# A change to a kernel

A Trainium2 kernel in raw Bass. Each change is traced through the code before it is run; then its result is given, and at the end why.

## The inputs

From the reference program:

~~~python
kernel_name = 'mk_flamingo_gated_d2_seqx_r8_5d1c3a'
~~~

The reference program's inputs, by name, type and shape:

~~~text
x: float32 [64, 64, 256]
ctx_2048: float32 [64, 64, 256]
g_xattn: float32 [2]
g_ffn: float32 [2]
L0_xattn_Wq: float32 [256, 256]
L0_xattn_bq: float32 [256]
L0_xattn_Wk: float32 [256, 256]
L0_xattn_bk: float32 [256]
L0_xattn_Wv: float32 [256, 256]
L0_xattn_bv: float32 [256]
L0_xattn_Wo: float32 [256, 256]
L0_xattn_bo: float32 [256]
L0_ffn_gate_w: float32 [16, 256]
L0_ffn_gate_b: float32 [16]
L0_ffn_w1: float32 [16, 176, 256]
L0_ffn_b1: float32 [16, 176]
L0_ffn_w2: float32 [16, 256, 176]
L0_ffn_b2: float32 [16, 256]
L0_ffn_w3: float32 [16, 176, 256]
L0_ffn_b3: float32 [16, 176]
L0_ffn_ws1: float32 [352, 256]
L0_ffn_bs1: float32 [352]
L0_ffn_ws2: float32 [256, 352]
L0_ffn_bs2: float32 [256]
L0_ffn_ws3: float32 [352, 256]
L0_ffn_bs3: float32 [352]
L1_xattn_w: float32 [256]
L1_xattn_u: float32 [256]
L1_ffn_gate_weight: float32 [64, 256]
L1_ffn_gate_up_weights: float32 [64, 256, 192]
L1_ffn_down_weights: float32 [64, 96, 256]
~~~

## The kernel

This version passes the check below. Parts that the changes do not touch are left out, as marked.

~~~python
from contextlib import ExitStack
import concourse.bass as bass
from concourse import mybir
F32 = mybir.dt.float32
BF16 = mybir.dt.bfloat16
I32 = mybir.dt.int32
U32 = mybir.dt.uint32
ALU = mybir.AluOpType
ACT = mybir.ActivationFunctionType
AX = mybir.AxisListType.X
P = 128
D = 256
KC = D // P
NTOK = 64 * 64
NT = NTOK // P
GT = 4
GS = GT * P
NG = NTOK // GS
HEADS = 16
HD = D // HEADS
TB = P // HD
NN = GS // TB
BR = P // HEADS
BC = NN // BR
SEQ = 64
GB = GS // SEQ
# ... lines 27 to 31 left out
TD = 16
YB = 8
HB = 4
NB = TD // HB
# ... lines 36 to 39 left out
RS = NB
SUM_ROOM = 8
# ... lines 42 to 48 stand in the diff
        self.MH = hidden // chunks
        self.tiles = -(-(NTOK * top // P + experts - 1) // TD) * TD
# ... lines 51 to 56 left out
def flamingo(nc, x, ctxT, gates, wqkvT, bqkv, woT, bo, gate0T, gate0b, exp0, exp0b, sh1T, sh3T, sh2T, shb, bs2,
             wkv_w, wkv_u, gate1T, exp1, out):
    qkv_d = nc.dram_tensor("qkv_d", (NG, 3, D, GS), F32).ap()
    o_d = nc.dram_tensor("o_d", (NG, D, GS), F32).ap()
    x_d = nc.dram_tensor("x_d", (P, NT * D), F32).ap()
    xs_d = {L.name: nc.dram_tensor(f"xs_{L.name}", (L.tiles * P, RW), F32).ap() for L in (L0, L1)}
    void_d = nc.dram_tensor("void_d", (VE * P, RW), F32).ap()
    y_d = {L.name: nc.dram_tensor(f"y_{L.name}", (NTOK * CHOICES + VE * P, D), F32).ap() for L in (L0, L1)}
    ctx = ExitStack()
    with ctx:
# ... lines 67 to 72 left out
        def sem(name):
            return ctx.enter_context(nc.semaphore(name))
# ... lines 75 to 80 stand in the diff
        before = sb("before", [P, P], BF16)
        tgate = sb("tgate", [P, 4])
        stats = sb("stats", [P, NT, 6])
        mean = sb("mean", [P, NT])
        rstd = sb("rstd", [P, NT])
        mean_v = sb("mean_v", [P, NT])
# ... lines 87 to 96 left out
        ps = ctx.enter_context(nc.psum_tensor("ps", [P, 8, 512], F32))
        with ExitStack() as st:
            s_ = sb_in(st)
            k_diag = [s_(f"k_diag{s}", [P, TB, HEADS, NN]) for s in range(2)]
            k_end = nc.sbuf_base
# ... lines 102 to 115 stand in the diff
            n_x = s_("n_x", [P, 2, GT, D])
            a_w = s_("a_w", [P, 3 * KC, D])
# ... lines 118 to 125 stand in the diff
                ge=s_("r_ge", [P, GT, E]), s=s_("r_s", [P, GT, E]), m=s_("r_m", [P, GT, E], BF16),
                t1=s_("r_t1", [P, GT]), t2=s_("r_t2", [P, GT]), val=s_("r_val", [P, GT, CHOICES]),
# ... lines 128 to 135 left out
        with ExitStack() as st:
            s_ = sb_in(st)
            s_("h_x", [P, NB, HB, RW])
# ... lines 139 to 143 left out
            d_o = s_("d_o", [P, 2, KC, GS])
# ... lines 145 to 151 left out
            e_sg = s_("e_sg", [P, 2, GS])
            e_h = s_("e_h", [P, 3, GS])
            g0_end = nc.sbuf_base
            assert g0_end <= k_end
        with ExitStack() as st:
            s_ = sb_in(st)
            s_("h_x", [P, NB, HB, RW])
            r_l["b"] = routing(s_, L1.E)
            e_g1 = s_("e_g1", [P, KC, L1.E])
            g1_end = nc.sbuf_base
        with ExitStack() as st:
            s_ = sb_in(st)
            h_x = s_("h_x", [P, NB, HB, RW])
            h_ix = s_("h_ix", [P, NB * HB], I32)
            h_oh = s_("h_oh", [P, HB, CH1])
            h_mw = s_("h_mw", [P, HB, 2, CH1])
            h_sum = s_("h_sum", [P, NB, HB, 2])
# ... lines 169 to 172 left out
            with ExitStack() as st1:
# ... lines 174 to 176 left out
                if nc.sbuf_base < g1_end:
                    s1("gap1", [P, (g1_end - nc.sbuf_base) // 4])
                w1_base = nc.sbuf_base
                w_all1 = s1("w_all1", [P, L1.E * L1.W])
                in_front = (nc.sbuf_top - big - w1_base) // (L1.W * 4)
# ... lines 182 to 184 left out
            if nc.sbuf_base < g0_end:
                s_("gap", [P, (g0_end - nc.sbuf_base) // 4])
            w_all0 = s_("w_all0", [P, L0.E * L0.W])
            assert nc.sbuf_base <= nc.sbuf_top - big, (nc.sbuf_base, nc.sbuf_top - big)
        with ExitStack() as st:
            s_ = sb_in(st)
            s_("h_x", [P, NB, HB, RW])
            s_("routing", [P, (g1_end - nc.sbuf_base) // 4])
# ... lines 193 to 196 left out
            w_v = s_("w_v", [P, 2, KC, GS])
# ... lines 198 to 210 left out
            w_end = nc.sbuf_base
            k_a = s_("k_a", [P, GT, L0.K * D])
            assert nc.sbuf_base <= nc.sbuf_top - big, (nc.sbuf_base, nc.sbuf_top - big)
        with ExitStack() as st:
            s_ = sb_in(st)
            s_("h_x", [P, NB, HB, RW])
            c_a = s_("c_a", [P, GT, CHOICES * D])
            c_x = s_("c_x", [P, GT, D])
            assert nc.sbuf_base <= nc.sbuf_top - big
        free_first = -(-(w_end - w1_base) // (L1.W * 4))
        weight_parts = [(free_first, in_front), (0, free_first), (in_front, L1.E)]
        stage_done = sem("stage_done")
        spacer = sem("spacer")
        in_sem = sem("in_sem")
        in_count = [0]
        x_in = [sem(f"x_in{q}") for q in range(4)]
        const_ready = sem("const_ready")
        tanh_done = sem("tanh_done")
        var_ready = sem("var_ready")
        std_ready = sem("std_ready")
        xn_ready = sem("xn_ready")
# ... lines 232 to 240 stand in the diff
        sc_done = sem("sc_done")
        sub_done = sem("sub_done")
# ... lines 243 to 248 left out
        ot_ready = sem("ot_ready")
        o_st = [sem(f"o_st{s}") for s in range(2)]
        o_in = [sem(f"o_in{s}") for s in range(2)]
        op_done = sem("op_done")
# ... lines 253 to 259 stand in the diff
        front_free = sem("front_free")
        g_var = sem("g_var")
# ... lines 262 to 278 left out
        lay = {}
        for L in (L0, L1):
# ... lines 281 to 287 stand in the diff
                u_done=sem(f"u_done{n}"),
                b_done=sem(f"b_done{n}"),
# ... lines 290 to 315 left out
        wk_in = sem("wk_in")
        wk_var = sem("wk_var")
        wk_std = sem("wk_std")
        wk_xn = sem("wk_xn")
        wk_tr = sem("wk_tr")
# ... lines 321 to 327 stand in the diff
        void_in = sem("void_in")
        void1_st = sem("void1_st")
        block = ctx.enter_context(nc.Block())
        stages = ["A", "B", "G0", "H0", "M", "H1", "I1"]
# ... lines 332 to 355 left out
                room[j] = room.get(j, 0) + 1
        halves = [h_x[:, NB - 1].rearrange("p j c -> p (j c)")[:, 0:CHOICES // 2 * D], s_b[:]]
# ... lines 358 to 367 stand in the diff
                sp.dma_start(dst, src).then_inc(in_sem, 16)
# ... lines 369 to 389 stand in the diff
                for t in range(TB):
                    rows = slice(HD * t, HD * t + HD)
                    sp.dma_start(k_diag[s][rows, t], qk_v[bass.ds(g, 1), 0, t].rearrange("a d h n -> (a d) h n"))\
                      .then_inc(kq_in[s], 16)
# ... lines 394 to 400 stand in the diff
                q_load(g, s)
            def v_load(g):
                for t in range(TB):
# ... lines 404 to 416 stand in the diff
            kq_load(2, 0)
            sp.wait_ge(pv_done, 1)
# ... lines 419 to 421 left out
            with sp.Fori(1, NG // 2 - 1) as b:
# ... lines 423 to 430 left out
            def attended(g):
                sp.wait_ge(o_st[g % 2], 16 * (g // 2 + 2))
# ... lines 433 to 444 left out
            sp.dma_start(e_b[:], shb).then_inc(shared_in, 16)
            sp.dma_start(e_bs2[:], bs2.partition_broadcast(P)).then_inc(shared_in, 16)
# ... lines 447 to 452 stand in the diff
                e = 4 * (g - 2)
                if e < L0.E:
# ... lines 455 to 458 left out
            end_stage(sp, "G0")
# ... lines 460 to 486 left out
            def slots(L):
                q = lay[L.name]
                nb = NB_OF[L.name]
                rows = xs_d[L.name].rearrange("(n p) c -> p n c", p=P)
# ... lines 491 to 495 left out
                for m in range(max(n, max(load_at, default=0) + 1)):
                    if m < n:
# ... lines 498 to 500 left out
                        sp.dma_start(h_x[:, m % nb], rows[:, m * HB:(m + 1) * HB, :]).then_inc(q["x_in"][m % nb], 16)
                    if L is L0 and nb <= m < nb + L1.tiles // VT:
# ... lines 503 to 506 left out
            sp.wait_ge(void1_st, 16 * (L1.tiles // VT))
            end_stage(sp, "H0")
            y_of = of_tokens(L0)
            def context_in(g):
                if g >= 2:
                    sp.wait_ge(wk_vu, g - 1)
                sp.dma_start(w_v[:, g % 2], ctx_v[g]).then_inc(wk_v[g % 2], 16)
            def residual_out(g):
                sp.wait_ge(wk_yu, g + 1)
                cols = slice(g * GT * D, (g + 1) * GT * D)
# ... lines 517 to 523 stand in the diff
            for g in range(NG):
                if g:
# ... lines 526 to 536 left out
            end_stage(sp, "M")
            slots(L1)
            end_stage(sp, "H1")
# ... lines 540 to 549 left out
            end_stage(sp, "I1")
        n_load = {"A": 3, "H0": 4}
        w_count = {"a": L0.E // 4, "b": L0.E // 4 + sum(-(-(e1 - e0) // WB) for e0, e1 in weight_parts)}
        @block.gpsimd
        def _(pool):
            pool.memset(ones[:], 1.0)
            pool.memset(ones_h[:], 1.0)
            voids = k_diag[0][:].rearrange("p t h n -> p (t h n)")[:, 0:VE * RW].rearrange("p (n c) -> p n c", c=RW)
# ... lines 558 to 560 left out
            pool.affine_select(out=ident[:], in_=ones[:], pattern=[[-1, P]], compare_op=ALU.is_equal, fill=0.0,
# ... lines 562 to 570 left out
            count(voids[:, :, RW - 1], [[P, VE]], base=NTOK * CHOICES, step=1)
            for L in (L0, L1):
                for k in range(4):
                    pool.memset(place[L.name][:, k:k + 1], float(1 << L.bits * k))
# ... lines 575 to 584 stand in the diff
            def voids_in(first, last):
                for i in range(first, last):
                    pool.dma_start(default_rows[i], default_tiles).then_inc(void0_st, 16)
                    pool.wait_ge(void0_st, 16 * i + 16)
            n_void = L0.tiles // VT
            voids_in(0, n_void // 3)
            end_stage(pool, "A")
# ... lines 592 to 602 left out
            def dispatch(L):
                q = lay[L.name]
                for g in range(NG):
                    pool.wait_ge(g_slot, done[L.name] + g + 1)
                    for j in range(GT):
                        for k in range(L.K):
                            pool.indirect_dma_start(
                                xs_d[L.name], bass.IndirectOffsetOnAxis(ap=slot_of[:, g * GT + j, k:k + 1], axis=0),
                                h_x[:, g % NB, j, :], None).then_inc(q["row_st"][g % NB], 16)
            def dispatched(L):
                for s in range(NB):
                    pool.wait_ge(lay[L.name]["row_st"][s], 16 * GT * L.K * (NG // NB))
            def experts(L):
                q = lay[L.name]
                def body(b):
                    for s in range(TD):
                        i = TD * b + s
                        pool.wait_ge(q["y_done"], i + YB + 1)
                        pool.sem_inc(spacer, 1)
                        pool.indirect_dma_start(
                            y_d[L.name], bass.IndirectOffsetOnAxis(ap=h_ix[:, s:s + 1], axis=0),
# ... lines 624 to 630 left out
            end_stage(pool, "B")
            dispatch(L0)
            dispatched(L0)
            end_stage(pool, "G0")
            experts(L0)
            end_stage(pool, "H0")
# ... lines 637 to 646 left out
            end_stage(pool, "M")
            experts(L1)
            end_stage(pool, "H1")
# ... lines 650 to 685 stand in the diff
                        m = pe.matmul(ps[32 * (e // 2):32 * (e // 2) + 32, bank + c // 4, (c % 4) * P:(c % 4 + 1) * P],
                                      stationary(BR * c + e, HEADS * (1 - e % 2)), moving(BR * c + e),
                                      start=(e % 2 == 0), stop=(e % 2 == 1))
                return m
            def scores_of(g, s, b, used=True):
# ... lines 691 to 697 stand in the diff
                pe.wait_ge(o_done, g + 1)
                pe.wait_ge(ot_ready, g + 1)
                for c in range(BC):
                    m = pe.transpose(ps[:, 6 + c // 4, (c % 4) * P:(c % 4 + 1) * P],
                                     o_nm[:, c * P:(c + 1) * P], ident[:])
                m.then_inc(ot_done, 1)
            def results_of(g, back):
# ... lines 705 to 708 left out
                block_products(4, lambda n, z0: pT_pad[:, n, z0:z0 + 2 * HEADS],
                               lambda n: v_diag[:, :, :, n].rearrange("p t d -> p (t d)"))\
                    .then_inc(pv_done, 1)
            def exponentials_back(g, s):
                pe.wait_ge(exp_done, g + 1)
                for c in range(BC):
                    m = pe.transpose(ps[:, 2 + c // 4, (c % 4) * P:(c % 4 + 1) * P],
# ... lines 716 to 722 stand in the diff
            exponentials_back(1, 1)
            with pe.Fori(1, NG // 2) as b:
# ... lines 725 to 740 left out
            def turned(L, g):
                pe.wait_ge(g_norm, done[L.name] + g + 1)
                for j in range(GT):
                    for c in range(KC):
                        m = pe.transpose(ps[:, turn_bank[L.name] + c, j * P:(j + 1) * P], h_x[:, g % NB, j, c * P:(c + 1) * P],
                                         ident[:])
# ... lines 747 to 765 left out
            def experts_of_tiles(L, nth):
                pe.wait_ge(tiles_done, nth)
# ... lines 768 to 821 left out
            def experts(L, w_all):
                q = lay[L.name]
                h1 = L.H // L.NC
                def tr(i, s, b):
                    nb = NB_OF[L.name]
                    if s % HB == 0:
                        pe.wait_ge(q["x_in"][i // HB % nb], 16 * (i // HB // nb) + 16)
# ... lines 829 to 832 left out
                def up(i, s, e):
                    pe.wait_ge(q["t_ready"], i + 3)
                    for c in range(KC):
                        m = pe.matmul(ps[:, 2 + s % 2, 0:2 * L.H], h_xT[:, s % 2, c, :],
                                      w_all[:, bass.ds(e * L.W + c * 2 * L.H, 2 * L.H)],
                                      start=(c == 0), stop=(c == KC - 1))
                    m.then_inc(q["u_done"], 1)
                def turn(i, s):
                    pe.wait_ge(q["h_done"], i + 3)
                    for j in range(L.NC):
                        m = pe.transpose(ps[0:h1, 4 + s % 2, j * P:(j + 1) * P],
                                         h_h[:, s % 2, j * h1:(j + 1) * h1], ident[:])
                    m.then_inc(q["ht_done"], 1)
                def down(i, s, e):
                    pe.wait_ge(q["ht_ready"], i + 3)
                    pe.wait_ge(q["y_done"], i + YB - 1)
                    for j in range(L.NC):
                        w = h1 + (1 if L.bias and j == 0 else 0)
                        m = pe.matmul(ps[:, 6 + s % 2, 0:D], h_hT[0:w, s % 2, j, :],
                                      w_all[0:w, bass.ds(e * L.W + L.up0 + j * D, D)],
# ... lines 853 to 882 left out
            end_stage(pe, "H0")
            def last_choices_summed():
                pe.wait_ge(k_in, 16)
                for h in range(2):
                    for k in range(L0.K):
                        m = pe.matmul(ps[:, h, :], ident[:], k_a[:, 2 * h:2 * h + 2, k * D:(k + 1) * D],
                                      start=(k == 0), stop=(k == L0.K - 1))
                m.then_inc(k_done, 1)
            def differences(g, c):
# ... lines 892 to 894 left out
                for v, (a, b) in enumerate(((o_prev, o_now), (key, o_now), (o_prev, largest), (key, largest))):
# ... lines 896 to 898 left out
                    pe.matmul(ps[:, spread[n % 3], :], ident[:], a, start=True, stop=False)
                    pe.matmul(ps[:, spread[n % 3], :], minus[:], b, start=False, stop=True).then_inc(wk_less, 1)
            def keys_turned(g):
                pe.wait_ge(wk_xn, g + 1)
                for j in range(GT):
                    for c in range(KC):
                        m = pe.transpose(ps[:, 4 + c, j * P:(j + 1) * P], w_n1[:, j, c * P:(c + 1) * P], ident[:])
                m.then_inc(wk_tr, 1)
            def states_back(g):
# ... lines 908 to 910 left out
                for j in range(GT):
                    for c in range(KC):
                        m = pe.transpose(ps[:, j // 2, (j % 2) * D + c * P:(j % 2) * D + c * P + P],
# ... lines 914 to 920 stand in the diff
                if g < NG:
                    differences(g, 0)
                    differences(g, 1)
                if g:
                    turned(L1, g - 1)
                    logits(L1, g - 1, e_g1)
# ... lines 927 to 933 left out
            end_stage(pe, "M")
            experts(L1, w_all1)
            end_stage(pe, "H1")
# ... lines 937 to 975 stand in the diff
                act.wait_ge(sub_done, g + 1)
                act.activation(probs[:, s], probs[:, s], ACT.Exp).then_inc(exp_done, 1)
            def exponentials_out(g):
                act.wait_ge(pt_done, g + 1)
                act.copy(pT_pad[:, :, HEADS:2 * HEADS],
                         ps[:, 2:4, :].rearrange("p a (n h) -> p (a n) h", h=HEADS)).then_inc(pt_ready, 1)
            def results_out(g, s, b):
                act.wait_ge(ot_done, g + 1)
                act.wait_ge(o_st[s], 16 * b + 16)
                act.copy(oT[:, s].rearrange("p h n -> p n h"),
                         ps[:, 6:8, :].rearrange("p a (n h) -> p (a n) h", h=HEADS)).then_inc(ot_ready, 1)
                act.wait_ge(ot_ready, g + 2)
                act.dma_start(ost_v[bass.ds(g, 1)].rearrange("a p h n -> (a p) h n"), oT[:, s])\
                   .then_inc(o_st[s], 16)
# ... lines 990 to 992 left out
            with act.Fori(1, NG // 2) as b:
# ... lines 994 to 997 left out
            def deviations(L, g):
                act.wait_ge(g_var, done[L.name] + g + 1)
                part = slice(g * GT, g * GT + GT)
                act.activation(rstd[:, part], mean_v[:, part], ACT.Sqrt).then_inc(g_std, 1)
            def turned(L, g):
                act.wait_ge(g_tr, done[L.name] + g + 1)
                for c in range(KC):
                    m = act.copy(e_xT[:, g % 2, c, :], ps[:, turn_bank[L.name] + c, :])
# ... lines 1006 to 1010 left out
            def shared_gate(g, q):
# ... lines 1012 to 1015 left out
                act.activation(e_sg[0:w, n % 2, :], ps[0:w, 4 + 2 * (n % 2), :], ACT.Silu, bias=e_b[0:w, q:q + 1])\
# ... lines 1017 to 1022 left out
            end_stage(act, "B")
# ... lines 1024 to 1036 left out
            end_stage(act, "G0")
            def experts(L):
                q = lay[L.name]
                h1 = L.H // L.NC
                def tr(i, s):
                    act.wait_ge(q["t_done"], i + 3)
                    act.wait_ge(q["u_done"], i + 1)
                    act.copy(h_xT[:, s % 2].rearrange("p c n -> p (c n)"), ps[:, s % 2, 0:D])\
                       .then_inc(q["t_ready"], 1)
                def gate(i, s):
                    if L.bias:
# ... lines 1048 to 1051 left out
                    src = h_gu[:, s % 2, 0:L.H] if L.bias else ps[:, 2 + s % 2, 0:L.H]
                    act.activation(h_sg[:, s % 2, 0:L.H], src, ACT.Silu).then_inc(q["s_done"], 1)
                def turn(i, s):
                    act.wait_ge(q["ht_done"], i + 3)
                    act.wait_ge(q["d_done"], i + 1)
                    act.copy(h_hT[0:h1, s % 2, 0:L.NC, :].rearrange("p j n -> p (j n)"),
# ... lines 1058 to 1086 left out
            end_stage(act, "H0")
            def key_deviations(n, part):
                act.wait_ge(wk_var, n)
                act.activation(rstd[:, part], mean_v[:, part], ACT.Sqrt).then_inc(wk_std, 1)
            def scaled(g, dst):
                for j in range(GT):
                    t = g * GT + j
                    m = act.activation(dst[:, j, 0:D], x_res[:, t, :], ACT.Identity, bias=mean[:, t:t + 1],
                                       scale=rstd[:, t:t + 1])
# ... lines 1096 to 1101 left out
            def rows_normalised(g):
                act.wait_ge(g_scale, g + 1)
                scaled(g, h_x[:, g % NB]).then_inc(g_norm, 1)
            def keys_turned(g):
                act.wait_ge(wk_tr, g + 1)
                for c in range(KC):
                    m = act.copy(w_k[:, c, :, 1:SEQ + 1], ps[:, 4 + c, :].rearrange("p (b t) -> p b t", t=SEQ))
                m.then_inc(wk_k, 1)
            def decays(g, c):
                outs = (w_a2[:, c, :, 1:SEQ + 1], w_e2[:, c, :, 1:SEQ + 1], w_ex[:, c, 0], w_ex[:, c, 1])
                shifts = (w_wu[:, c:c + 1], None, None, w_wu[:, KC + c:KC + c + 1])
                for v in range(4):
                    n = 4 * (2 * g + c) + v
                    src = ps[:, spread[n % 3], :].rearrange("p (b t) -> p b t", t=SEQ)
                    act.wait_ge(wk_less, n + 1)
                    if shifts[v] is None:
                        act.activation(outs[v], src, ACT.Exp).then_inc(wk_exp, 1)
                    else:
                        act.activation(outs[v], src, ACT.Exp, bias=shifts[v]).then_inc(wk_exp, 1)
            key_deviations(1, slice(0, NT - GT))
# ... lines 1122 to 1128 stand in the diff
                    decays(g, 1)
                if g:
# ... lines 1131 to 1134 left out
                if g == 1:
                    key_deviations(2, slice(NT - GT, NT))
# ... lines 1137 to 1139 left out
            end_stage(act, "M")
            experts(L1)
            end_stage(act, "H1")
            end_stage(act, "I1")
        @block.vector
        def _(dve):
            dve.sem_inc(sh_h, 2)
            for L in (L0, L1):
                dve.sem_inc(lay[L.name]["h_done"], 2)
                dve.sem_inc(lay[L.name]["y_done"], YB)
            def group_stats(g):
                for j in range(GT):
                    t = g * GT + j
                    dve.bn_stats(stats[:, bass.ds(t, 1), :].rearrange("p a k -> p (a k)"),
                                 x_res[:, bass.ds(t, 1), :].rearrange("p a d -> p (a d)"))
            def moments(nth, have_stats=False):
                if not have_stats:
                    with dve.Fori(0, NG) as g:
# ... lines 1158 to 1161 left out
                dve.tensor_tensor(mean_v[:], stats[:, :, 2], stats[:, :, 5], ALU.add)
                dve.drain()
                dve.tensor_scalar(mean[:], mean[:], 0.5, None, ALU.mult)
                dve.tensor_scalar(mean_v[:], mean_v[:], 1.0 / D, EPS, ALU.mult, ALU.add)
                dve.tensor_tensor(tmp_t[:], tmp_t[:], tmp_t[:], ALU.mult)
                dve.drain()
                dve.scalar_tensor_tensor(mean_v[:], tmp_t[:], 0.25, mean_v[:], ALU.mult, ALU.add)\
                   .then_inc(var_ready, 1)
                dve.wait_ge(std_ready, nth)
                dve.reciprocal(rstd[:], rstd[:])
                dve.drain()
            def normed(dst, t):
# ... lines 1174 to 1197 stand in the diff
            def less_maxima(g, s, used):
                dve.wait_ge(sc_done, g + 1)
# ... lines 1200 to 1203 left out
                dve.tensor_tensor(probs[:, s].rearrange("p (n g) -> p n g", g=HEADS), by_key,
                                  smax[:].unsqueeze(2).to_broadcast([P, BC * TB, HEADS]), ALU.subtract)\
                   .then_inc(sub_done, 1)
            def their_sums(g, s):
                dve.wait_ge(exp_done, g + 1)
                dve.reduce_sum(rsum[:, s], probs[:, s].rearrange("p (n g) -> p n g", g=HEADS), AX)
# ... lines 1210 to 1226 left out
            with dve.Fori(1, NG // 2) as b:
# ... lines 1228 to 1231 left out
            def tiles_of(g, ap):
                return ap[:, bass.ds(g * GT, GT), :]
            def group_of(g, ap):
                return tiles_of(g, ap).rearrange("p t d -> p (t d)")
            def moments_of(g, ready=None):
                for t in range(g * GT, g * GT + GT):
                    dve.bn_stats(stats[:, t, :], x_res[:, t, :])
                moments_from_stats(slice(g * GT, g * GT + GT), ready)
            def moments_from_stats(part, ready):
                dve.drain()
                dve.tensor_tensor(tmp_t[:, part], stats[:, part, 1], stats[:, part, 4], ALU.subtract)
                dve.tensor_tensor(mean_v[:, part], stats[:, part, 2], stats[:, part, 5], ALU.add)
# ... lines 1244 to 1246 left out
                dve.tensor_scalar(mean_v[:, part], mean_v[:, part], 1.0 / D, EPS, ALU.mult, ALU.add)
                dve.tensor_scalar(mean[:, part], mean[:, part], 0.5, None, ALU.mult)
                dve.drain()
                dve.scalar_tensor_tensor(mean_v[:, part], tmp_t[:, part], 0.25, mean_v[:, part], ALU.mult, ALU.add)\
                   .then_inc(ready or g_var, 1)
            def normalised_rows(L, g):
                q = lay[L.name]
                part = slice(g * GT, g * GT + GT)
                if g >= NB:
                    dve.wait_ge(q["row_st"][g % NB], 16 * GT * L.K * (g // NB))
                dve.tensor_copy(h_x[:, g % NB, :, RW - CH1 - 1:RW], tail[:, part, :])
                dve.wait_ge(g_std, done[L.name] + g + 1)
                dve.reciprocal(rstd[:, part], rstd[:, part])
                dve.drain()
                for j in range(GT):
                    t = g * GT + j
                    m = dve.tensor_scalar(h_x[:, g % NB, j, 0:D], x_res[:, t, :], mean[:, t:t + 1], rstd[:, t:t + 1],
# ... lines 1264 to 1345 left out
                dve.tensor_scalar(r["on"][:], r["new"][:], 0.0, None, ALU.is_gt)
# ... lines 1347 to 1356 left out
                dve.tensor_tensor(r["on"][:], r["on"][:], r["d"][:], ALU.mult)
# ... lines 1358 to 1370 left out
            def tiles_of_experts(L, nth):
# ... lines 1372 to 1379 left out
                dve.wait_ge(tiles_sum, nth)
# ... lines 1381 to 1463 left out
            def experts(L):
                q = lay[L.name]
                nb = NB_OF[L.name]
                def compare(i):
                    slot = i // HB % nb
                    dve.wait_ge(q["x_in"][slot], 16 * (i // HB // nb) + 16)
# ... lines 1470 to 1483 left out
                def hidden(i, s, e):
                    if L.bias:
                        dve.wait_ge(q["u_done"], i + 3)
                        dve.tensor_tensor(h_gu[:, s % 2, :], ps[:, 2 + s % 2, 0:2 * L.H],
                                          w_bias[:, bass.ds(e * 2 * L.H, 2 * L.H)], ALU.add).then_inc(q["b_done"], 1)
# ... lines 1489 to 1491 left out
                    src = h_gu[:, s % 2, L.H:2 * L.H] if L.bias else ps[:, 2 + s % 2, L.H:2 * L.H]
# ... lines 1493 to 1496 left out
                def result(i, s, used):
                    if used is not None:
                        dve.wait_ge(q["y_st"][s % YB], 16 * used)
                        dve.sem_inc(spacer, 1)
# ... lines 1501 to 1588 left out
            moments_from_stats(slice(0, NT - GT), wk_var)
            end_stage(dve, "H0")
# ... lines 1591 to 1597 left out
            def scale_of(part):
                dve.reciprocal(rstd[:, part], rstd[:, part])
                dve.drain()
                return dve.scalar_tensor_tensor(mean[:, part], mean[:, part], -1.0, rstd[:, part], ALU.mult, ALU.mult)
# ... lines 1602 to 1604 left out
            def row_scales(g):
                part = slice(g * GT, g * GT + GT)
                if g >= NB:
                    dve.wait_ge(lay["b"]["row_st"][g % NB], 16 * GT * L1.K * (g // NB))
                dve.tensor_copy(h_x[:, g % NB, :, RW - CH1 - 1:RW], tail[:, part, :])
# ... lines 1610 to 1652 left out
            def residual(g):
                dve.wait_ge(wk_yt, g + 1)
                dve.scalar_tensor_tensor(group_of(g, x_res), ps[:, 0:2, :].rearrange("p a n -> p (a n)"),
                                         tgate[:, 1:2], group_of(g, x_res), ALU.mult, ALU.add).then_inc(wk_yu, 1)
                dve.drain()
# ... lines 1658 to 1664 stand in the diff
            dve.drain()
# ... lines 1666 to 1669 left out
            for g in range(NG + 1):
# ... lines 1671 to 1686 left out
                if g == 2:
                    key_scales(2, slice(NT - GT, NT))
# ... lines 1689 to 1699 left out
            end_stage(dve, "M")
            experts(L1)
            end_stage(dve, "H1")
# ... lines 1703 to 1712 left out
            end_stage(dve, "I1")
def kernel(**inputs):
# ... lines 1715 to 1737 left out
    feeds = dict(
        x=a["x"].reshape(NTOK, D),
        ctxT=np.ascontiguousarray(a["ctx_2048"].reshape(NTOK, D).T),
# ... lines 1741 to 1747 left out
        gate1T=a["L1_ffn_gate_weight"].T, exp1=exp1,
# ... lines 1749 to 1759 left out
~~~

## The check

Each version is built for the chip and then run in the instruction-level simulator with its race detector on. The run must end, and the outputs must be finite and agree with the reference within bounds. A version can fail by a data race, a semaphore race, a deadlock, NaN or inf, wrong values, a read of memory that it has not written, or a refusal by the build. The simulator fills memory that was never written with NaN and refuses most reads of bytes that still belong to an earlier tile.

## Change 1, to the kernel above

~~~diff
--- before.py
+++ after.py
@@ -42,7 +42,7 @@
 NB_OF = {"a": NB, "b": NB - 1}
 ROUND = 12582912.0
 VT = YB
-VE = 16
+VE = VT
 class Layer:
     def __init__(self, name, experts, top, hidden, chunks, bias):
         self.name, self.E, self.K, self.H, self.NC, self.bias = name, experts, top, hidden, chunks, bias
@@ -75,6 +75,8 @@
         sb = sb_in(ctx)
         big = NT * D * 4
         x_res = nc.alloc_sbuf_tensor_at("x_res", [P, NT, D], F32, offset=nc.sbuf_top - big)
+        q_room = 3 * HEADS * NN * 4
+        q_first = nc.alloc_sbuf_tensor_at("q_pad0", [P, 3 * HEADS, NN], F32, offset=nc.sbuf_top - big - q_room)
         ident = sb("ident", [P, P])
         ones = sb("ones", [P, P])
         ones_h = sb("ones_h", [P, P], BF16)
@@ -102,14 +104,14 @@
             v_diag = s_("v_diag", [P, TB, HD, NN])
             bo_row = s_("bo_row", [P, D])
             a_base = nc.sbuf_base
-            q_pad = s_("q_pad", [P, 2, 3 * HEADS, NN])
+            q_pad = [q_first, s_("q_pad1", [P, 3 * HEADS, NN])]
             probs = s_("probs", [P, 2, BC * P])
             pT_pad = s_("pT_pad", [P, NN, 3 * HEADS])
             o_nm = s_("o_nm", [P, BC * P])
             oT = s_("oT", [P, 2, HEADS, NN])
             smax = s_("smax", [P, BC * TB])
             rsum = s_("rsum", [P, 2, BC * TB])
-            assert nc.sbuf_base <= nc.sbuf_top - big
+            assert nc.sbuf_base <= nc.sbuf_top - big - q_room
         with ExitStack() as st:
             s_ = sb_in(st)
             s_("diagonals", [P, (a_base - nc.sbuf_base) // 4])
@@ -118,8 +120,9 @@
             a_b = s_("a_b", [P, 3 * KC])
             a_ctx = s_("a_ctx", [P, 2, KC, GS])
             a_xT = s_("a_xT", [P, 2, KC, GS])
-            a_out = s_("a_out", [P, 2, 3 * KC, GS])
-            assert nc.sbuf_base <= nc.sbuf_top - big
+            a_kv = s_("a_kv", [P, 2, 2 * KC, GS])
+            a_q = s_("a_q", [P, KC, GS])
+            assert nc.sbuf_base <= nc.sbuf_top - big - q_room, (nc.sbuf_base, nc.sbuf_top - big - q_room)
         def routing(s_, E):
             r = dict(
                 p=s_("r_p", [P, GT, E]), by=s_("r_by", [P, GT, E]), hot=s_("r_hot", [P, GT, E]),
@@ -232,9 +235,12 @@
         tr_done = sem("tr_done")
         xT_ready = sem("xT_ready")
         ctx_in = [sem(f"ctx_in{s}") for s in range(2)]
-        proj_done = sem("proj_done")
-        proj_out = sem("proj_out")
-        qkv_st = [sem(f"qkv_st{s}") for s in range(2)]
+        kv_done = sem("kv_done")
+        kv_out = sem("kv_out")
+        kv_st = [sem(f"kv_st{s}") for s in range(2)]
+        q_done = sem("q_done")
+        q_out = sem("q_out")
+        q_st = sem("q_st")
         pad_zero = sem("pad_zero")
         kq_in = [sem(f"kq_in{s}") for s in range(2)]
         v_in = sem("v_in")
@@ -253,7 +259,6 @@
         d_in = sem("d_in")
         bo_in = sem("bo_in")
         gate_in = sem("gate_in")
-        gate1_in = sem("gate1_in")
         shared_in = sem("shared_in")
         void0_st = sem("void0_st")
         diag_zero = sem("diag_zero")
@@ -281,7 +286,7 @@
             n = L.name
             lay[n] = dict(
                 row_st=[sem(f"row_st{n}{s}") for s in range(RS)],
-                x_in=[sem(f"x_in{n}{s}") for s in range(NB)],
+                x_in=[sem(f"x_in{n}{s}") for s in range(NB_OF[n])],
                 ix_ready=sem(f"ix_ready{n}"),
                 t_done=sem(f"t_done{n}"),
                 t_ready=sem(f"t_ready{n}"),
@@ -321,7 +326,6 @@
         wk_k = sem("wk_k")
         k_in = sem("k_in")
         k_done = sem("k_done")
-        k_used = sem("k_used")
         w_in = sem("w_in")
         x_st = sem("x_st")
         out_st = sem("out_st")
@@ -358,10 +362,11 @@
         def four_experts(eng, L, q):
             word = eng.value_load(tile_w[0:1, bass.ds(q, 1)], min_val=0, max_val=(1 << 4 * L.bits) - 1)
             return [(word >> L.bits * k) & (L.E - 1) for k in range(4)]
+        def wait_stage(eng, name):
+            eng.wait_ge(stage_done, 5 * (stages.index(name) + 1))
         def end_stage(eng, name):
-            n = stages.index(name) + 1
             eng.drain().then_inc(stage_done, 1)
-            eng.wait_ge(stage_done, 5 * n)
+            wait_stage(eng, name)
         @block.sync
         def _(sp):
             def load(dst, src):
@@ -369,21 +374,25 @@
                 in_count[0] += 1
             def loaded():
                 sp.wait_ge(in_sem, 16 * in_count[0])
+            ctx_v = ctxT.rearrange("(c p) (g n) -> g p c n", p=P, n=GS)
             x_v = x.rearrange("(t p) d -> p t d", p=P)
-            for q in range(4):
+            def a_context(g):
+                if g >= 2:
+                    sp.wait_ge(kv_done, 2 * KC * (g - 1))
+                sp.dma_start(a_ctx[:, g % 2], ctx_v[g]).then_inc(ctx_in[g % 2], 16)
+            def x_load(q):
                 part = slice(q * NT // 4, (q + 1) * NT // 4)
                 sp.dma_start(x_res[:, part, :], x_v[:, part, :]).then_inc(x_in[q], 16)
             load(a_w[:], wqkvT.rearrange("(a p) n -> p a n", p=P))
+            a_context(0)
             load(a_b[:], bqkv)
+            x_load(0)
             load(tgate[:], gates.partition_broadcast(P))
-            ctx_v = ctxT.rearrange("(c p) (g n) -> g p c n", p=P, n=GS)
-            def a_group(b, s):
-                sp.wait_ge(proj_done, 12 * b + 6 * s + 6)
-                sp.dma_start(a_ctx[:, s], ctx_v[bass.ds(2 * b + s, 1)].rearrange("a p c n -> (a p) c n"))\
-                  .then_inc(ctx_in[s], 16)
-            with sp.Fori(0, NG // 2) as b:
-                for s in range(2):
-                    a_group(b, s)
+            a_context(1)
+            for q in range(1, 4):
+                x_load(q)
+            for g in range(2, NG):
+                a_context(g)
             qk_v = qkv_d.rearrange("u j (h d) (t n) -> u j t d h n", h=HEADS, t=TB)
             v_v = qkv_d.rearrange("u j (g d) (t n) -> u j t g d n", g=HEADS, t=TB)
             def k_load(g, s):
@@ -394,7 +403,7 @@
             def q_load(g, s):
                 for t in range(TB):
                     rows = slice(HD * t, HD * t + HD)
-                    sp.dma_start(q_pad[rows, s, HEADS:2 * HEADS],
+                    sp.dma_start(q_pad[s][rows, HEADS:2 * HEADS],
                                  qk_v[bass.ds(g, 1), 2, t].rearrange("a d h n -> (a d) h n")).then_inc(kq_in[s], 16)
             def kq_load(g, s):
                 k_load(g, s)
@@ -404,13 +413,14 @@
                     sp.dma_start(v_diag[HEADS * t:HEADS * t + HEADS, t],
                                  v_v[bass.ds(g, 1), 1, t].rearrange("a g d n -> (a g) d n")).then_inc(v_in, 16)
             sp.wait_ge(diag_zero, 1)
-            sp.wait_ge(qkv_st[0], 16 * 2)
+            sp.wait_ge(kv_st[0], 16 * 3)
             k_load(0, 0)
             v_load(0)
-            sp.wait_ge(qkv_st[1], 16 * 2)
+            sp.wait_ge(q_st, 16 * 2)
+            q_load(0, 0)
+            sp.wait_ge(kv_st[1], 16 * 3)
             k_load(1, 1)
             end_stage(sp, "A")
-            q_load(0, 0)
             q_load(1, 1)
             sp.dma_start(bo_row[:], bo.partition_broadcast(P)).then_inc(bo_in, 16)
             sp.wait_ge(sc_done, 1)
@@ -447,6 +457,8 @@
             default_rows = xs_d["b"].rearrange("(n p r) c -> n p (r c)", p=P, r=VT)
             default_tiles = void_d[0:VT * P].rearrange("(p r) c -> p (r c)", p=P)
             end_stage(sp, "B")
+            for s in range(2):
+                sp.wait_ge(o_st[s], 16 * (NG // 2 + 1))
             for g in range(2, NG):
                 sp.wait_ge(op_done, g - 1)
                 attended(g)
@@ -517,7 +529,7 @@
                 sp.dma_start(x_d[:, cols], x_res[:].rearrange("p t d -> p (t d)")[:, cols]).then_inc(x_st, 16)
             sp.dma_start(w_wu[:, 0:KC], wkv_w).then_inc(wk_in, 16)
             sp.dma_start(w_wu[:, KC:2 * KC], wkv_u).then_inc(wk_in, 16)
-            sp.dma_start(e_g1[:], gate1T.rearrange("(c p) n -> p c n", p=P)).then_inc(gate1_in, 16)
+            sp.dma_start(e_g1[:], gate1T.rearrange("(c p) n -> p c n", p=P)).then_inc(wk_in, 16)
             context_in(0)
             context_in(1)
             sp.dma_start(k_a[:], y_of[NG - 1, :, :, 0:L0.K * D]).then_inc(k_in, 16)
@@ -575,10 +587,10 @@
             count(tail[:, :, 1:CH1], [[P * CHOICES, NT], [1, CHOICES]], step=CHOICES)
             pool.drain().then_inc(const_ready, 4)
             pool.dma_start(void_d.rearrange("(n p) c -> p n c", p=P), voids).then_inc(void_in, 16)
+            pool.memset(k_diag[1][:], 0.0)
+            pool.memset(v_diag[:], 0.0)
             pool.wait_ge(void_in, 16)
-            for s in range(2):
-                pool.memset(k_diag[s][:], 0.0)
-            pool.memset(v_diag[:], 0.0)
+            pool.memset(k_diag[0][:], 0.0)
             pool.drain().then_inc(diag_zero, 1)
             default_rows = xs_d["a"].rearrange("(n p r) c -> n p (r c)", p=P, r=VT)
             default_tiles = void_d[0:VT * P].rearrange("(p r) c -> p (r c)", p=P)
@@ -650,36 +662,46 @@
             end_stage(pool, "I1")
         @block.tensor
         def _(pe):
-            pe.sem_inc(tr_done, 2)
-            pe.sem_inc(proj_done, 12)
             for L in (L0, L1):
                 for name in ("t_done", "u_done", "ht_done", "d_done"):
                     pe.sem_inc(lay[L.name][name], 2)
-            def transposes(n, s):
-                pe.wait_ge(xn_ready, n + 1)
-                pe.wait_ge(xT_ready, n + 1)
+            def transposes(g):
+                pe.wait_ge(xn_ready, g + 1)
+                if g:
+                    pe.wait_ge(xT_ready, g)
                 for j in range(GT):
                     for c in range(KC):
-                        m = pe.transpose(ps[:, c, j * P:(j + 1) * P], n_x[:, s, j, c * P:(c + 1) * P], ident[:])
+                        m = pe.transpose(ps[:, c, j * P:(j + 1) * P], n_x[:, g % 2, j, c * P:(c + 1) * P], ident[:])
                 m.then_inc(tr_done, 1)
+            def projection(j, src):
+                for c in range(KC):
+                    m = pe.matmul(ps[:, 2 + j, :], a_w[:, (j // KC) * KC + c, (j % KC) * P:(j % KC) * P + P],
+                                  src[:, c, :], start=(c == 0), stop=(c == KC - 1))
+                return m
+            def keys_and_values(g):
+                pe.wait_ge(ctx_in[g % 2], 16 * (g // 2) + 16)
+                for j in range(2 * KC):
+                    if g:
+                        pe.wait_ge(kv_out, 2 * KC * (g - 1) + j + 1)
+                    projection(j, a_ctx[:, g % 2]).then_inc(kv_done, 1)
+            def queries(g):
+                pe.wait_ge(xT_ready, g + 1)
+                for j in range(KC):
+                    if g:
+                        pe.wait_ge(q_out, KC * (g - 1) + j + 1)
+                    projection(2 * KC + j, a_xT[:, g % 2]).then_inc(q_done, 1)
             pe.wait_ge(const_ready, 4)
             pe.wait_ge(in_sem, 16 * n_load["A"])
-            with pe.Fori(0, NG // 2) as b:
-                for s in range(2):
-                    g = 2 * b + s
-                    transposes(g, s)
-                    pe.wait_ge(ctx_in[s], 16 * b + 16)
-                    for j in range(3 * KC):
-                        if j == 2 * KC:
-                            pe.wait_ge(xT_ready, g + 2)
-                        pe.wait_ge(proj_out, 6 * g + j + 1)
-                        src = a_ctx if j < 2 * KC else a_xT
-                        for c in range(KC):
-                            m = pe.matmul(ps[:, 2 + j, :],
-                                          a_w[:, (j // KC) * KC + c, (j % KC) * P:(j % KC) * P + P],
-                                          src[:, s, c, :], start=(c == 0), stop=(c == KC - 1))
-                        m.then_inc(proj_done, 1)
-            end_stage(pe, "A")
+            for g in range(3):
+                keys_and_values(g)
+            transposes(0)
+            for g in range(NG):
+                if g + 3 < NG:
+                    keys_and_values(g + 3)
+                if g + 1 < NG:
+                    transposes(g + 1)
+                queries(g)
+            pe.drain().then_inc(stage_done, 1)
             def block_products(bank, stationary, moving):
                 for c in range(BC):
                     for e in range(BR):
@@ -691,7 +713,7 @@
                 pe.wait_ge(kq_in[s], 16 * 2 * TB * b + 16 * 2 * TB)
                 if used:
                     pe.wait_ge(sub_done, g)
-                block_products(0, lambda n, z0: q_pad[:, s, z0:z0 + 2 * HEADS, n],
+                block_products(0, lambda n, z0: q_pad[s][:, z0:z0 + 2 * HEADS, n],
                                lambda n: k_diag[s][:, :, :, n].rearrange("p t h -> p (t h)"))\
                     .then_inc(sc_done, 1)
             def results_back(g):
@@ -716,7 +738,10 @@
                                      probs[:, s, c * P:(c + 1) * P], ident[:])
                 m.then_inc(pt_done, 1)
             pe.wait_ge(pad_zero, 1)
+            pe.wait_ge(xT_ready, NG)
             scores_of(0, 0, 0, False)
+            wait_stage(pe, "A")
+            pe.wait_ge(pad_zero, 2)
             exponentials_back(0, 0)
             scores_of(1, 1, 0)
             results_of(0, False)
@@ -914,7 +939,7 @@
                                          w_y[:, c].rearrange("p b t -> p (b t)")[:, j * P:(j + 1) * P], ident[:])
                 m.then_inc(wk_yt, 1)
             keys_turned(0)
-            pe.wait_ge(gate1_in, 16)
+            pe.wait_ge(wk_in, 48)
             for g in range(NG + 1):
                 if g:
                     states_back(g - 1)
@@ -937,39 +962,56 @@
             end_stage(pe, "I1")
         @block.scalar
         def _(act):
-            act.sem_inc(xT_ready, 1)
-            act.sem_inc(proj_out, 6)
             act.sem_inc(ot_ready, 1)
             for s in range(2):
-                act.sem_inc(qkv_st[s], 16)
                 act.sem_inc(o_st[s], 16)
             for L in (L0, L1):
                 act.sem_inc(lay[L.name]["t_ready"], 2)
                 act.sem_inc(lay[L.name]["ht_ready"], 2)
-            def std(nth):
-                act.wait_ge(var_ready, nth)
-                act.activation(rstd[:], mean_v[:], ACT.Sqrt).then_inc(std_ready, 1)
+            kv_v = qkv_d.rearrange("u j (c p) n -> u p (j c) n", p=P)
+            def keys_and_values_out(g):
+                s = g % 2
+                if g >= 2:
+                    act.wait_ge(kv_st[s], 16 * (g // 2))
+                for j in range(2 * KC):
+                    act.wait_ge(kv_done, 2 * KC * g + j + 1)
+                    act.activation(a_kv[:, s, j, :], ps[:, 2 + j, :], ACT.Identity, bias=a_b[:, j:j + 1])\
+                       .then_inc(kv_out, 1)
+                act.wait_ge(kv_out, 2 * KC * (g + 1))
+                act.dma_start(kv_v[g, :, 0:2 * KC], a_kv[:, s]).then_inc(kv_st[s], 16)
+            def queries_out(g):
+                if g:
+                    act.wait_ge(q_st, 16 * g)
+                for j in range(KC):
+                    act.wait_ge(q_done, KC * g + j + 1)
+                    act.activation(a_q[:, j, :], ps[:, 2 + 2 * KC + j, :], ACT.Identity,
+                                   bias=a_b[:, 2 * KC + j:2 * KC + j + 1]).then_inc(q_out, 1)
+                act.wait_ge(q_out, KC * (g + 1))
+                act.dma_start(kv_v[g, :, 2 * KC:3 * KC], a_q[:]).then_inc(q_st, 16)
+            def rows_turned(g):
+                act.wait_ge(tr_done, g + 1)
+                if g >= 2:
+                    act.wait_ge(q_done, KC * (g - 1))
+                for c in range(KC):
+                    m = act.copy(a_xT[:, g % 2, c, :], ps[:, c, :])
+                m.then_inc(xT_ready, 1)
             act.wait_ge(in_sem, 16 * n_load["A"])
             act.activation(tgate[:], tgate[:], ACT.Tanh).then_inc(tanh_done, 1)
-            std(1)
-            qkv_v = qkv_d.rearrange("u j (c p) n -> u p (j c) n", p=P)
-            with act.Fori(0, NG // 2) as b:
-                for s in range(2):
-                    g = 2 * b + s
-                    act.wait_ge(proj_done, 6 * g + 6)
-                    act.wait_ge(tr_done, g + 3)
-                    act.copy(a_xT[:, s, 0, :], ps[:, 0, :])
-                    act.copy(a_xT[:, s, 1, :], ps[:, 1, :]).then_inc(xT_ready, 1)
-                    act.wait_ge(qkv_st[s], 16 * b + 16)
-                    for j in range(3 * KC):
-                        act.wait_ge(proj_done, 6 * g + j + 13)
-                        act.activation(a_out[:, s, j, :], ps[:, 2 + j, :], ACT.Identity,
-                                       bias=a_b[:, j:j + 1]).then_inc(proj_out, 1)
-                    act.wait_ge(proj_out, 6 * g + 12)
-                    act.dma_start(qkv_v[bass.ds(g, 1)].rearrange("a p j n -> (a p) j n"), a_out[:, s])\
-                       .then_inc(qkv_st[s], 16)
+            keys_and_values_out(0)
+            keys_and_values_out(1)
+            act.wait_ge(var_ready, 1)
+            act.activation(rstd[:], mean_v[:], ACT.Sqrt).then_inc(std_ready, 1)
+            keys_and_values_out(2)
+            rows_turned(0)
+            for g in range(NG):
+                if g + 3 < NG:
+                    keys_and_values_out(g + 3)
+                if g + 1 < NG:
+                    rows_turned(g + 1)
+                queries_out(g)
             for s in range(2):
-                act.wait_ge(qkv_st[s], 16 * (NG // 2 + 1))
+                act.wait_ge(kv_st[s], 16 * (NG // 2))
+            act.wait_ge(q_st, 16 * NG)
             end_stage(act, "A")
             ost_v = o_d.rearrange("u (h d) (t n) -> u (d t) h n", h=HEADS, t=TB)
             def exponentials(g, s):
@@ -1122,7 +1164,7 @@
             act.wait_ge(wk_pad, 1)
             keys_normalised(0)
             keys_turned(0)
-            act.wait_ge(wk_in, 32)
+            act.wait_ge(wk_in, 48)
             for g in range(NG + 1):
                 if g < NG:
                     decays(g, 0)
@@ -1174,24 +1216,26 @@
                 return dve.tensor_scalar(dst, x_res[:, bass.ds(t, 1), :].rearrange("p a d -> p (a d)"),
                                          mean[:, bass.ds(t, 1)], rstd[:, bass.ds(t, 1)],
                                          ALU.subtract, ALU.mult)
-            def norm_group(n, g, s):
-                dve.wait_ge(tr_done, n + 1)
-                dve.sem_inc(spacer, 1)
+            def norm_group(g):
+                if g >= 2:
+                    dve.wait_ge(tr_done, g - 1)
                 for j in range(GT):
-                    m = normed(n_x[:, s, j, :], g * GT + j)
+                    m = normed(n_x[:, g % 2, j, :], g * GT + j)
                 m.then_inc(xn_ready, 1)
+            for side in (slice(0, HEADS), slice(2 * HEADS, 3 * HEADS)):
+                dve.memset(q_pad[0][:, side], 0.0)
+            dve.drain().then_inc(pad_zero, 1)
             for q in range(4):
                 dve.wait_ge(x_in[q], 16)
                 for g in range(q * NG // 4, (q + 1) * NG // 4):
                     group_stats(g)
             dve.drain()
             moments(1, have_stats=True)
-            with dve.Fori(0, NG // 2) as b:
-                for s in range(2):
-                    norm_group(2 * b + s, 2 * b + s, s)
+            for g in range(NG):
+                norm_group(g)
             end_stage(dve, "A")
             for side in (slice(0, HEADS), slice(2 * HEADS, 3 * HEADS)):
-                dve.memset(q_pad[:, :, side], 0.0)
+                dve.memset(q_pad[1][:, side], 0.0)
                 dve.memset(pT_pad[:, :, side], 0.0)
             dve.drain().then_inc(pad_zero, 1)
             by_key = ps[:, 0:2, :].rearrange("p a (n g) -> p (a n) g", g=HEADS)
@@ -1658,7 +1702,7 @@
                 moments_of(g)
             key_scales(1, slice(0, NT - GT))
             no_rows_yet(L1)
-            dve.wait_ge(wk_in, 32)
+            dve.wait_ge(wk_in, 48)
             dve.wait_ge(wk_pad, 1)
             dve.memset(w_max[:], 1.0)
             dve.tensor_scalar(minus[:], ident[:], -1.0, None, ALU.mult)
~~~

### Trace

1. Hunks in order.
   - `VE = VT`: void rows 16·128 become 8·128 (`void_d`, `y_d`, `voids`).
   - `q_first`: fixed address below `x_res`. `q_pad` becomes a list of two tensors.
   - Stage A: `a_out` splits into `a_kv` and `a_q`.
   - Semaphores: `proj_*` and `qkv_st` become `kv_*` and `q_*`; `gate1_in` and `k_used` go; `x_in` is sized by `NB_OF`.
   - `wait_stage` is split out of `end_stage`.
   - sync: unrolled context loads, early `q_load(0, 0)`, new `o_st` waits, `e_g1` moved to `wk_in`.
   - gpsimd: memsets reordered.
   - PE and ACT: stage A rewritten; PE passes the end of A without waiting.
   - DVE: `q_pad[0]` sides zeroed first, `norm_group` unrolled.
   - Three waits become waits on `wk_in` for 48.

2. Constants: HD = 16, TB = 8, NN = 64, BR = 8, BC = 8, NG = 8, KC = 2. `q_room` = 3·16·64·4 = 12288 bytes. Stage A after `a_base` holds 8192 + 6144 + 24 + 8192 + 8192 + 16384 + 4096 = 51224 bytes; stage B holds 12288 + 8192 + 12288 + 4096 + 8192 + 256 + 512 = 45824. Below them stand `k_diag` 65536, `v_diag` 32768 and `bo_row` 1024; above them 12288 + 32768. That makes 195608 with stage A, against about 208 KiB = 212992, leaving roughly 17 KiB for the permanent tensors. Part of those are left out, so the total cannot be closed. Both asserts were tightened by `q_room`, so no stage A or B tensor overlaps `q_first`.

3. Do later stages collide with `q_first`? `w_all0` and others may reach up to `sbuf_top - big`, over it. Their printed loads follow `end_stage(sp, "B")`, by which PE has finished its reads. The DMAs that wrote it were waited for through `kq_in`. The ordering holds on the printed lines.

4. Semaphore count: added are `kv_done`, `kv_out`, two `kv_st`, `q_done`, `q_out`, `q_st`, seven; removed are `proj_done`, `proj_out`, two `qkv_st`, `gate1_in`, `k_used` and one `x_inb`, seven. The total is unchanged. With nb = 3 for L1, `m % nb` and `i // HB % nb` index 0 to 2, so the shorter list suffices.

5. Void rows: `default_tiles = void_d[0:VT * P]` already used only the first 1024. Do tiles i and i+8 scatter to the same rows of `y_d` at once? `result` waits `y_st[s % YB]` first, and the scatter waits `y_done` ≥ i+YB+1, so tile i−8 has landed. The overlap already existed and is ordered.

6. Context loads: `a_context(2)` waits `kv_done` ≥ 4, the end of PE's group 0; `a_context(7)` waits 24, the end of group 5, same slot. PE waits `ctx_in[g % 2]` at 16, 32, 48, 64. Each later DMA is issued after PE consumed the former, so no two increments compete for a wait. In stage A `in_sem` has three loads and a wait for 48.

7. PE: kv(0), kv(1), kv(2), tr(0), then kv(g+3), tr(g+1), q(g). Banks: kv 2–5, queries 6–7, transposes 0–1.
   - kv(1), j=0 waits `kv_out` ≥ 1; kv(7), j=3 waits 28, group 6 evacuated.
   - tr(g) waits `xT_ready` ≥ g, so ACT has read banks 0 and 1 of group g−1.
   - q(1) waits `q_out` ≥ 1 and 2; q(7) waits 13 and 14.
   
   Every bank is read before PE rewrites it.

8. ACT: out(0), out(1), Sqrt, out(2), turned(0), then out(g+3), turned(g+1), queries_out(g). Can the removed initial increments leave a cycle? kv(2) needs out(1), which precedes the wait on `var_ready`; DVE's moments need only x. tr(0) needs `xn_ready` 1, after Sqrt. kv(3) needs out(2), before turned(0). tr(1) needs turned(0). q(0) then runs and queries_out(0) follows turned(1). Middle, g=3: kv(6) needs out(5) from ACT's trip 2; out(6), turned(4), queries_out(3) match PE's kv(6), tr(4), q(3). Last: turned(7) comes in trip 6 and trip 7 holds only queries. No cycle.

9. Buffer reuse: `a_xT[g % 2]` is rewritten after `q_done` ≥ 2(g−1), so q(g−2) is done. `a_kv` waits `kv_st[s]` ≥ 16·(g//2); `a_q` waits `q_st` ≥ 16·g. The output DMAs wait for `kv_out` or `q_out`, so the writes have landed. DVE's `n_x[g % 2]` waits `tr_done` ≥ g−1. The final waits 64 and 128 equal all stores.

10. Layout: `kv_v[g, :, 0:4]` is K and V, `4:6` is Q, agreeing with `qk_v` indices 0 and 2, `v_v` index 1, weights `(j // KC) * KC + c` and bias columns 4 and 5.

11. Early loads: `k_load(0, 0)` follows `diag_zero` and `kv_st[0]` ≥ 48 (groups 0, 2, 4 stored); `q_load(0, 0)` follows `q_st` ≥ 32; `k_load(1, 1)` follows `kv_st[1]` ≥ 48. Each needs only the first store, and successive stores on one semaphore are serialised by ACT. As the Trainium skill's DMA page states, only the full count tells that data landed; these waits use it. gpsimd zeroes `k_diag[0]` only after `void_in`, and the other memsets touch no bytes of `voids`.

12. PE ahead of the barrier: after `pe.drain().then_inc(stage_done, 1)` it waits `pad_zero` 1 and `xT_ready` 8, then `scores_of(0, 0, 0, False)` waits `kq_in[0]` 256 = 16 DMAs of 16, all issued before sync's end of A. It writes banks 0 and 1, last read by turned(7), which `xT_ready` 8 covers. ACT may still read 6 and 7. The Trainium skill's PSUM page makes bank × quadrant the unit of collision; these are different banks. Could `stage_done` reach 5 with PE counted twice? `wait_stage(pe, "A")` precedes PE's next increment, so no.

13. `q_pad[1]` and `pT_pad` overlap stage A buffers. DVE zeroes them after its end of A, sync loads `q_pad[1]` after its own, and PE waits `pad_zero` 2 before the products that use them. `q_pad[0]` is zeroed on rows 0–15 and 32–47 and loaded on 16–31, across all 128 partitions, so the read is complete.

14. `oT` moves down 12288 bytes and may meet the early `w_all0` loads. Sync now waits both `o_st` ≥ 80 = 16 + 4·16, every store of `oT`, before G0. That is reachable and closes it.

15. `wk_in` gets exactly three printed increments, issued without a wait between them; PE, ACT and DVE all wait 48. Whether left-out lines still name `k_used` or `std` cannot be seen.

16. Weighing: no fault was found on the printed lines. The riskiest new access is PE's write of banks 0 and 1 and its read of `q_pad[0]` before the stage A barrier; `pe.wait_ge(xT_ready, NG)`, `pad_zero` and `kq_in[0]` close it. Residual risk is unseen space and unseen uses of removed names. The forecast is a pass.

Verdict before the run: it passes the check (chance of passing: 83 in 100).

### Result

The version passed the check.

## Why change 1 passed

A near version failed with a data race:

~~~text
RaceCondition: Single-core race (core 0)
WRITE(w_all0_1) without proper synchronization with prior op READ(oT_1) that updates o_st0 to 80, but this WRITE only waited on o_st0 >= 64. Both are SDMA packets (numbered per (queue, engine) ring, over the whole run, in the order their producers registered them): prior is packets on HWDGE queue of Activation (qActDynamicHW) engines 0,1,2,3,4,5,6,7,8,9,10,11,12,13,14,15 (#22 on engine 0); current is packets on HWDGE queue of SP (qSPDynamicHW) engines 0,1,2,3,4,5,6,7,8,9,10,11,12,13,14,15 (#225 on engine 0): different DMA queues, and nothing but a waited semaphore orders packets across queues. [cut]
[cut]
~~~

From that version to this one:

~~~diff
--- before.py
+++ after.py
@@ -458,4 +458,6 @@
             default_tiles = void_d[0:VT * P].rearrange("(p r) c -> p (r c)", p=P)
             end_stage(sp, "B")
+            for s in range(2):
+                sp.wait_ge(o_st[s], 16 * (NG // 2 + 1))
             for g in range(2, NG):
                 sp.wait_ge(op_done, g - 1)
~~~

The weak place is the reuse of `oT`'s bytes. With one slot of `q_pad` moved to `q_first`, everything allocated after it, `oT` included, sits 12288 bytes lower, within reach of an early `w_all0` load.

`o_st[0]` begins at 16 and each of slot 0's four stores adds 16, so the last store (group 6) brings it to 80. In the loop, `attended(4)` waits 16·(4//2 + 2) = 64, and only `attended(6)` waits 80. The near version could therefore write `w_all0` at g = 5 while the last store still read `oT`. Its message says this: a READ of `oT` that takes `o_st0` to 80, a write that waited for 64, two DMA queues. `end_stage(sp, "B")` did not order them.

The only lines that differ are `for s in range(2):` and `sp.wait_ge(o_st[s], 16 * (NG // 2 + 1))`, which wait 80 on both slots before the first load. The deciding rule comes from the message ("nothing but a waited semaphore orders packets across queues"), and the Trainium skill's DMA page agrees: the completion semaphore is the ordering available. Before the change `oT` lay higher and, likely, clear of those early loads; the exact addresses are not printed.

On a chip. No chip run of this version is shown, and a pass in the simulator leaves that open.

The trace in hindsight. The forecast was right. Step 14 decided it: it computed the 12288-byte shift, named the early `w_all0` loads, and closed them with 80 = 16 + 4·16, the value in the message. Step 3 rests partly on left-out lines: it says "Their printed loads follow `end_stage(sp, "B")`", but no load of `w_all0` is printed; only `if e < L0.E:` stands there. The pass settles for the simulator the open doubts on total space (step 2) and on leftover uses of `k_used` or `std` (step 15).

To carry over. When a layout change moves a buffer that an HWDGE DMA still reads, check each later load on another queue that may land on its new bytes: its issuing queue should first wait for the count of the last reading DMA, or another engine should wait for it before a stage barrier that the issuing queue then passes, since a wait for an earlier store's count or a stage barrier without such a wait does not order them.
